# A change to a kernel

A Trainium2 kernel in raw Bass. Each change is traced through the code before it is run; then its result is given, and at the end why.

## The inputs

From the reference program:

~~~python
kernel_name = 'mk_gnn_preln_d2_gnn_r32_72d554'
~~~

The reference program's inputs, by name, type and shape:

~~~text
x: float32 [3125, 256]
src: int32 [53125]
dst: int32 [53125]
edge_attr_64: float32 [53125, 64]
L0_gnn_W1: float32 [64, 256]
L0_gnn_b1: float32 [256]
L0_gnn_W2: float32 [256, 256]
L0_gnn_b2: float32 [256]
L0_gnn_U1: float32 [512, 256]
L0_gnn_c1: float32 [256]
L0_gnn_U2: float32 [256, 256]
L0_gnn_c2: float32 [256]
L1_gnn_W_in: float32 [256, 256]
L1_gnn_b_in: float32 [256]
L1_gnn_W_out: float32 [256, 256]
L1_gnn_b_out: float32 [256]
~~~

## The kernel

This version passes the check below. Parts that the changes do not touch are left out, as marked.

~~~python
import concourse.bass as bass
from concourse import mybir
from contextlib import ExitStack
FP32 = mybir.dt.float32
FP16 = mybir.dt.float16
BF16 = mybir.dt.bfloat16
FP8 = mybir.dt.float8e4
I32 = mybir.dt.int32
U32 = mybir.dt.uint32
ALU = mybir.AluOpType
ACT = mybir.ActivationFunctionType
AX = mybir.AxisListType
N_NODES = 3125
N_EDGES = 53125
D = 256
R = 64
P = 125
NT = N_NODES // P
EC = N_EDGES // P
NSTEPS = 6
EPS = 1e-5
WIN = 128
GW = 1
# ... lines 24 to 42 left out
BATCH = 4
NB = (PATCHES + BATCH - 1) // BATCH
RING = 3
LAG = 33
SL = 5
# ... lines 48 to 54 left out
CH = 5
NCHUNK = NT // CH
LOW = 2048.0
WIDE = 112
PARTS = ((0, WIDE), (WIDE, P))
LAND = 16 * len(PARTS)
def move(eng, to, of, landed):
    for a, b in PARTS:
        eng.dma_start(to[a:b], of[a:b]).then_inc(landed, 16)
class Link:
    def __init__(self, eng, sem):
        self.eng, self.sem, self.n = eng, sem, 0
    def __call__(self, ins):
        self.n += 1
        ins.then_inc(self.sem, 1)
        self.eng.wait_ge(self.sem, self.n)
# ... lines 71 to 90 left out
def prepare(nc, t, x, src, dst, attr, in_order, h_dram, ids_dram, W1, b1, W2, b2):
    with ExitStack() as ctx:
        sb = lambda n, s, d: ctx.enter_context(nc.sbuf_tensor(n, s, d))
        sem = lambda n: ctx.enter_context(nc.semaphore(n))
# ... lines 95 to 101 left out
        after = sb("after", [CHK, (N_EDGES - 1) // CHK], I32)
# ... lines 103 to 120 left out
        made, chain, var_ready, std_ready, norm_ready, h_ready, h_out = (
            sem(n) for n in ("made", "prep_chain", "var_ready", "std_ready", "norm_ready", "h_ready", "h_out"))
        ids_copied, w_in, starts_set, rows_at, raw_floats, raw_turned = (
# ... lines 124 to 134 left out
        block = ctx.enter_context(nc.Block())
        @block.sync
        def _(sp):
            sp.dma_start(t.dst_i[:, :], dst.rearrange("(p c) -> p c", p=P)).then_inc(ids_in, 16)
            sp.dma_start(here[:, :], dst[0:N_EDGES - 1].rearrange("(p c) -> p c", p=CHK)).then_inc(next_in, 16)
            sp.dma_start(after[:, :], dst[1:N_EDGES].rearrange("(p c) -> p c", p=CHK)).then_inc(next_in, 16)
            x_v = x.rearrange("(n p) d -> p n d", p=P)
            for c in range(CHUNKS):
                move(sp, xs[:, c * XC:(c + 1) * XC, :], x_v[:, c * XC:(c + 1) * XC, :], x_in[c])
            h_v = h_dram.rearrange("(n p) d -> p n d", p=P)
            for c in range(CHUNKS):
                sp.wait_ge(h_ready, c + 1)
                move(sp, h_v[:, c * XC:(c + 1) * XC, :], hs[:, c * XC:(c + 1) * XC, :], h_out)
            sp.wait_ge(h_out, LAND * CHUNKS)
            sp.wait_ge(ids_copied, 32)
            sort_sync(sp)
        @block.gpsimd
        def _(pool):
# ... lines 153 to 177 left out
        def _(pe):
            pe.wait_ge(made, 13)
            for b in range(NT):
                pe.wait_ge(hot_made, b + 2)
                last = nc.tensor.matmul(ps_hot[0:NT, 0:EC], pick[:, NT - 1 - b:2 * NT - 1 - b], hot[:, b, :],
                                        start=(b == 0), stop=(b == NT - 1))
            last.then_inc(histogram, 1)
            pe.wait_ge(groups_ready, 1)
            nc.tensor.matmul(ps[:, 0:1], t.before[0:NT, :], groups, start=True, stop=True).then_inc(ends_set, 1)
            pe.wait_ge(passed_ready, 1)
            for c in range(IDC):
                last = nc.tensor.matmul(ps_start[0:IDW, c:c + 1], passed[0:NT - 1, 1, c * IDW:(c + 1) * IDW], t.ones[0:NT - 1, 0:1],
                                        start=True, stop=True)
            last.then_inc(starts_set, 1)
            for k in range(2):
                last = nc.tensor.matmul(ps_row[:, k, 0:NG], t.ones[0:NT - 1, :], passed[0:NT - 1, k, :], start=True, stop=True)
            pe.wait_ge(falls_ready, 1)
            nc.tensor.matmul(ps_row[:, 1, NG:NG + 1], t.ones[0:CHK, :], falls[:, :], start=True, stop=True).then_inc(rows_set, 1)
            turn_ids(nc, pe, t, raw_f, ps_ids, raw_floats, raw_turned)
            sort_tensor(pe)
        @block.scalar
        def _(act):
            for odd in range(2):
                act.dma_start(t.w1[odd * R:(odd + 1) * R, :], W1).then_inc(w_in, 16)
            act.dma_start(t.w2[:, :, :], W2.rearrange("(m p) n -> p m n", p=128)).then_inc(w_in, 16)
            act.dma_start(t.b1c[:, :], b1.rearrange("(m p) -> p m", p=128), allow_slow_non_contiguous=True).then_inc(w_in, 16)
            act.dma_start(t.b2_all[:, :], b2.partition_broadcast(128)).then_inc(w_in, 16)
            for k, a in enumerate((src, dst)):
                act.dma_start(ids_dram[k].rearrange("(o n) -> o n", o=1), a.rearrange("(o n) -> o n", o=1)).then_inc(ids_copied, 16)
            for c in range(CHUNKS):
                at = slice(c * XC, (c + 1) * XC)
                act.wait_ge(var_ready, c + 1)
                nc.scalar.activation(rstd[:, at], nmr[:, at], ACT.Sqrt).then_inc(std_ready, 1)
                act.wait_ge(norm_ready, c + 1)
                for n in range(c * XC, (c + 1) * XC):
                    last = nc.scalar.activation(hs[:, n, :], xs[:, n, :], ACT.Relu, bias=nmr[:, n:n + 1],
                                                scale=rstd[:, n:n + 1])
                last.then_inc(h_ready, 1)
                if c == 2:
                    act.wait_ge(rows_set, 1)
                    nc.scalar.copy(t.group_bucket[:, :], ps_row[:, 0, 0:NG]).then_inc(bucket_set, 1)
                    nc.scalar.copy(t.group_bucket_i[:, :], ps_row[:, 0, 0:NG])
            act.wait_ge(w_in, 5 * 16)
        @block.vector
        def _(dve):
# ... lines 223 to 285 left out
def edge_sort(nc, t, ctx, src, attr, in_order, ids_dram, order_known, raw, raw_f, ps_ids, raw_in, raw_floats, raw_turned):
    sb = lambda n, s, d: ctx.enter_context(nc.sbuf_tensor(n, s, d))
    sem = lambda n: ctx.enter_context(nc.semaphore(n))
# ... lines 289 to 303 left out
    ids_in, chain, filled, passed, counted, totals, all_scattered, ids_copied = (
# ... lines 305 to 310 left out
    def sync(sp):
# ... lines 312 to 316 left out
        with sp.If(sp.value_load(t.unsorted[0:1, 0:1], min_val=0, max_val=N_EDGES) > 0):
# ... lines 318 to 325 left out
            for k in range(2):
                sp.dma_start(ids_dram[k].rearrange("(o n) -> o n", o=1), in_order[k].rearrange("(o n) -> o n", o=1)).then_inc(ids_copied, 16)
            sp.wait_ge(ids_copied, 32)
    def gpsimd(pool):
        pool.memset(t.gate_cell[:, :], 0.0).then_inc(passed, 1)
        def scatter(q, turn):
# ... lines 332 to 334 left out
            for s in range(SLOT):
                at = slot_pos[:, q, s:s + 1].bitcast(U32)
                for to, what in zip(in_order, (slot_src[:, q, s:s + 1], slot_dst[:, q, s:s + 1], attrs[:, q, s, :])):
                    to = to if len(to.shape) == 2 else to.rearrange("(n o) -> n o", o=1)
# ... lines 339 to 341 left out
        with pool.If(pool.value_load(t.unsorted[0:1, 0:1], min_val=0, max_val=N_EDGES) > 0):
# ... lines 343 to 348 left out
            pool.sem_inc(all_scattered, 1)
            gather_ids(pool, t, raw, in_order[0:2], raw_in)
    def tensor(pe):
        pe.wait_ge(order_known, 1)
        with pe.If(pe.value_load(t.unsorted[0:1, 0:1], min_val=0, max_val=N_EDGES) > 0):
            pe.wait_ge(counted, 1)
            nc.tensor.matmul(ps[:, 0:NPATCH], t.before[0:P, :], cnt[:, :], start=True, stop=True)
            nc.tensor.matmul(ps[:, 128:128 + NPATCH], t.ones[0:P, :], cnt[:, :], start=True, stop=True).then_inc(totals, 1)
            turn_ids(nc, pe, t, raw_f, ps_ids, raw_floats, raw_turned, 1)
    def vector(dve):
        v = nc.vector
        def fill(c, q, turn, landed):
# ... lines 361 to 363 left out
            v.tensor_copy(slot_src[:, q, :], src_i[:, bass.ds(c * SLOT, SLOT)]).then_inc(chain, 1)
            v.tensor_copy(slot_dst[:, q, :], t.dst_i[:, bass.ds(c * SLOT, SLOT)]).then_inc(chain, 1)
            v.tensor_copy(slot_pos[:, q, :], pos_i[:, bass.ds(c * SLOT, SLOT)]).then_inc(filled, 1)
        dve.wait_ge(order_known, 1)
        with dve.If(dve.value_load(t.unsorted[0:1, 0:1], min_val=0, max_val=N_EDGES) > 0):
# ... lines 369 to 375 left out
            with dve.Fori(0, NPATCH) as b:
                v.tensor_scalar(hot[:, :], patch[:, :], t.cols[0:P, bass.ds(b, 1)], None, ALU.is_equal).then_inc(chain, 1)
                dve.wait_ge(chain, b * 2 + (n1 + 1))
                v.tensor_reduce(cnt[:, bass.ds(b, 1)], hot[:, :], AX.X, ALU.add).then_inc(chain, 1)
                dve.wait_ge(chain, b * 2 + (n1 + 2))
            link.n = n1 + 2 * NPATCH
            dve.sem_inc(counted, 1)
# ... lines 383 to 388 left out
            with dve.Fori(0, NPATCH) as b:
                v.tensor_scalar(hot[:, :], patch[:, :], t.cols[0:P, bass.ds(b, 1)], None, ALU.is_equal).then_inc(chain, 1)
                dve.wait_ge(chain, b * 4 + (n2 + 1))
                v.tensor_tensor_scan(rank[:, :], hot[:, :], zeros[:, :], base[:, bass.ds(b, 1)], ALU.add, ALU.add).then_inc(chain, 1)
                dve.wait_ge(chain, b * 4 + (n2 + 2))
                v.tensor_tensor(hot[:, :], hot[:, :], rank[:, :], ALU.mult).then_inc(chain, 1)
                dve.wait_ge(chain, b * 4 + (n2 + 3))
                v.tensor_tensor(pos[:, :], pos[:, :], hot[:, :], ALU.add).then_inc(chain, 1)
                dve.wait_ge(chain, b * 4 + (n2 + 4))
# ... lines 398 to 406 left out
            dve.wait_ge(chain, link.n + 2 * NCH)
# ... lines 408 to 412 left out
        self.n, self.half, self.slot = slots * k + c, (slots // ring) * k + c // ring, c % ring
        self.deep, self.round = c % slots, k + c // slots
def need(eng, sem, value):
    if not isinstance(value, int) or value > 0:
        eng.wait_ge(sem, value)
# ... lines 418 to 430 left out
def split_row(nc, link, t, parts, row, work):
    v = nc.vector
    hi, rest = work[:, 0, :], work[:, 1, :]
    acc = work[:, 2, :]
    link(v.tensor_copy(parts[:, :], row[:, :]))
    link(v.tensor_copy(hi, parts[:, :]))
    link(v.tensor_scalar(acc, hi, t.ident[0:3, 0:1], None, ALU.mult))
    link(v.tensor_tensor(rest, row[:, :], hi, ALU.subtract))
    link(v.tensor_copy(parts[:, :], rest))
    link(v.tensor_copy(hi, parts[:, :]))
    link(v.scalar_tensor_tensor(out=acc, in0=hi, scalar=t.ident[0:3, 1:2], in1=acc, op0=ALU.mult, op1=ALU.add))
    link(v.tensor_tensor(rest, rest, hi, ALU.subtract))
    link(v.scalar_tensor_tensor(out=acc, in0=rest, scalar=t.ident[0:3, 2:3], in1=acc, op0=ALU.mult, op1=ALU.add))
    link(v.tensor_copy(parts[:, :], acc))
def edge_messages(nc, t, h_dram, attr, attr_in_order, U1, c1, U2, c2, Win, bin_):
    with ExitStack() as ctx:
        sb = lambda n, s, d: ctx.enter_context(nc.sbuf_tensor(n, s, d))
        pb = lambda n, s: ctx.enter_context(nc.psum_tensor(n, s, FP32))
        sem = lambda n: ctx.enter_context(nc.semaphore(n))
        w1, w2, b1c = t.w1, t.w2, t.b1c
        at = sb("attr_tile", [128, 2, NW, R], FP32)
# ... lines 452 to 459 left out
        psT = pb("psT", [128, 512])
# ... lines 461 to 465 left out
        (chain, opened, turned, copied, up_done, hid_ready, half_done, gate_done, seeded, gate_ready,
         msg_ready, high_ready, low_ready, hot_ready, sum_done, sum_added) = (sem("m_" + n) for n in names)
        rec_in = [sem("rec_in0"), sem("rec_in1")]
        hg_in = [sem(f"hg_in{q}") for q in range(DEEP)]
        DEPTH = 4
        LOADS = NW * 16
        block = ctx.enter_context(nc.Block())
        @block.sync
        def _(sp):
            def loads(attr):
                def step(back):
# ... lines 477 to 480 left out
                    for j in range(NW):
                        row = sp.value_load(t.group_row[0:1, bass.ds(g.n * NW + j, 1)], min_val=0, max_val=N_EDGES - GRP)
                        sp.dma_start(at[:, g.slot, j, :], attr[bass.ds(row, WIN), :]).then_inc(rec_in[g.slot], 16)
# ... lines 484 to 491 left out
            sp.dma_start(t.c2_all[:, :], c2.partition_broadcast(128)).then_inc(t.w_node, 16)
            sp.dma_start(t.wi[:, :, :], Win.rearrange("(m p) n -> p m n", p=128)).then_inc(t.w_node, 16)
            sp.dma_start(t.bir[:, :], bin_.partition_broadcast(3)).then_inc(t.w_node, 16)
            sp.dma_start(t.bi_all[:, :], bin_.partition_broadcast(128)).then_inc(t.w_node, 16)
        @block.gpsimd
        def _(pool):
            for n in range(TURNS):
                if n >= DEEP:
                    pool.wait_ge(msg_ready, n - DEEP + 1)
                for j in range(n * NW, (n + 1) * NW):
                    pool.indirect_dma_start(
                        out=hg[:, n % DEEP, j % NW, :], out_offset=None, in_=h_dram[:, :],
                        in_offset=bass.IndirectOffsetOnAxis(ap=t.src_of[:, j:j + 1].bitcast(U32), axis=0)
                    ).then_inc(hg_in[n % DEEP], 16)
        @block.tensor
        def _(pe):
# ... lines 508 to 525 left out
            def step(back):
                g = back(0)
                if g is not None:
                    pe.wait_ge(rec_in[g.slot], g.half * LOADS + LOADS)
# ... lines 530 to 533 left out
                    last.then_inc(turned, 1)
# ... lines 535 to 540 left out
                if g is not None:
                    pe.wait_ge(copied, g.n + 1)
# ... lines 543 to 560 left out
        def _(act):
# ... lines 562 to 568 left out
            def step(back):
                g = back(0)
                if g is not None:
                    act.wait_ge(turned, g.n + 1)
                    need(act, up_done, g.n - 1)
                    nc.scalar.copy(rT[:, g.slot, :], psT[:, 0:2 * WIN]).then_inc(copied, 1)
                g = back(3)
                if g is not None:
                    act.wait_ge(msg_ready, g.n + 1)
                    need(act, sum_done, (g.n - 1) * NW)
                    nc.scalar.mul(msg_hi[:, g.slot, :, 0:D], msg[:, :, :], MSG_SCALE / 2).then_inc(high_ready, 1)
# ... lines 580 to 587 left out
                if g is not None:
                    need(act, msg_ready, g.n)
                    for half, done in enumerate((half_done, gate_done)):
                        at = slice(2 * half, 2 * half + 2)
                        act.wait_ge(done, g.n + 1)
                        nc.scalar.activation(gate[:, at, :], psG[:, at, :], ACT.Tanh, scale=0.5).then_inc(gate_ready, 1)
# ... lines 594 to 597 left out
        def _(dve):
# ... lines 599 to 608 left out
            def step(back):
                g4 = back(4)
                if g4 is not None:
                    _, buckets = nc.values_load_multi_w_load_instructions(
# ... lines 613 to 617 left out
                if g is not None:
                    dve.wait_ge(high_ready, g.n + 1)
                    v.scalar_tensor_tensor(out=msg_lo[:, g.slot, :, :], in0=msg[:, :, :], scalar=MSG_SCALE / 2,
                                           in1=msg_hi[:, g.slot, :, 0:D], op0=ALU.mult, op1=ALU.subtract).then_inc(low_ready, 1)
# ... lines 622 to 640 left out
def node_stage(nc, t, y_dram, ids_dram):
    with ExitStack() as ctx:
        sb = lambda n, s, d: ctx.enter_context(nc.sbuf_tensor(n, s, d))
        pb = lambda n, s: ctx.enter_context(nc.psum_tensor(n, s, FP32))
        sem = lambda n: ctx.enter_context(nc.semaphore(n))
# ... lines 646 to 674 left out
        psT = pb("psT1", [128, 2, 512])
# ... lines 676 to 683 left out
        (chain, scaled_u, turned_, copied, up_done, hid_ready, down_done, base_set, base_ready, x1_ready,
         var_ready, std_ready, norm_ready, h2_ready, turned2, copied2, in_done, act_ready, acc_ready,
         high_ready, rest_ready, low_ready, stored) = (sem("n_" + n) for n in names)
        names = ["made", "split_ready", "summed", "starts_ready", "rows_set", "rows_ready", "raw_in", "raw_floats", "raw_turned",
                 "raw_placed", "squared", "norms", "norm_set", "b_split"]
        (made, split_ready, summed, starts_ready, rows_set, rows_ready, raw_in, raw_floats, raw_turned,
         raw_placed, squared, norms, norm_set, b_split) = (sem("q_" + n) for n in names)
# ... lines 691 to 700 left out
        block = ctx.enter_context(nc.Block())
        @block.sync
        def _(sp):
            for p in range(NP):
                sp.wait_ge(acc_ready, p + 1)
                move(sp, y_v[:, tiles(p), :], t.acc[:, tiles(p), :], stored)
            sp.wait_ge(stored, LAND * NP)
        @block.gpsimd
        def _(pool):
# ... lines 710 to 713 left out
            for s in range(STEPS):
                if s < NP:
                    pool.tensor_tensor(t.x1[:, tiles(s), :], t.x1[:, tiles(s), :], t.h[:, tiles(s), :], ALU.add).then_inc(base_set, 1)
# ... lines 717 to 727 left out
                if p >= 0:
                    pool.wait_ge(rest_ready, p + 1)
                    pool.tensor_scalar(t.term[0][:, tiles(p), D:2 * D], rest[:, 0:len(PAIRS[p]), :], LOW, None, ALU.mult).then_inc(low_ready, 1)
        @block.tensor
        def _(pe):
            pe.wait_ge(t.w_node, 16 * NODE_LOADS)
            for s in range(STEPS):
                if s < NP:
                    for n in PAIRS[s]:
                        if n > 1:
                            pe.wait_ge(copied, n - 1)
                        for m in range(4):
                            of = t.h[:, n, m * 128:(m + 1) * 128] if m < 2 else t.sums[:, n, (m - 2) * 128:(m - 1) * 128]
                            last = nc.tensor.transpose(psT[:, n % 2, m * P:(m + 1) * P], of, t.ident[0:P, 0:P])
                        last.then_inc(turned_, 1)
# ... lines 743 to 753 left out
                if 0 <= p < NP:
                    if p == 0:
                        pe.wait_ge(scaled_u, 1)
                    pe.wait_ge(copied, PAIRS[p][-1] + 1)
# ... lines 758 to 780 left out
                if 0 <= p < NP:
                    pe.wait_ge(hid_ready, p + 1)
                    if p > 0:
                        pe.wait_ge(x1_ready, p)
# ... lines 785 to 798 left out
                if 0 <= p < NP:
                    if p == 0:
                        pe.wait_ge(b_split, 1)
# ... lines 802 to 810 left out
        def _(act):
            act.wait_ge(t.w_node, 16 * NODE_LOADS)
            for s in range(STEPS):
                p = s - OUT
                if p >= 0:
                    act.wait_ge(in_done, p + 1)
                    if p > 0:
                        act.wait_ge(acc_ready, p)
                    nc.scalar.activation(sg[:, 0:len(PAIRS[p]), :], psY[0:P, 0:len(PAIRS[p]), :], ACT.Silu).then_inc(act_ready, 1)
                if s < NP:
                    for i, n in enumerate(PAIRS[s]):
                        act.wait_ge(turned_, n + 1)
                        if s > 1 and i == 0:
                            act.wait_ge(up_done, s - 1)
                        nc.scalar.copy(catT[:, s % 2, :, i * P:(i + 1) * P],
                                       psT[:, n % 2, 0:4 * P].rearrange("p (m c) -> p m c", m=4)).then_inc(copied, 1)
# ... lines 827 to 847 left out
                if p >= 0:
                    act.wait_ge(acc_ready, p + 1)
                    nc.scalar.copy(t.term[0][:, tiles(p), 0:D], t.acc[:, tiles(p), :]).then_inc(high_ready, 1)
        @block.vector
        def _(dve):
# ... lines 853 to 860 left out
            v.tensor_tensor(split.rearrange("p (b q) -> p b q", q=PPT), deg[:, :].rearrange("p (b o) -> p b o", o=1).to_broadcast([P, NT, PPT]),
                            in_patch[:, :].rearrange("p (o q) -> p o q", o=1).to_broadcast([P, NT, PPT]), ALU.mult).then_inc(split_ready, 1)
# ... lines 863 to 866 left out
            dve.sem_inc(b_split, 1)
# ... lines 868 to 914 left out
            for s in range(STEPS):
                p = s - OUT
                if p >= 0:
                    at, n = tiles(p), len(PAIRS[p])
                    dve.wait_ge(act_ready, p + 1)
                    v.tensor_scalar(t.acc[:, at, :], sg[:, 0:n, :], t.scale[0:P, 0:1], None, ALU.mult).then_inc(acc_ready, 1)
                p = s - DOWN
                if 0 <= p < NP:
# ... lines 923 to 925 left out
                    v.tensor_tensor(t.x1[:, at, :], t.x1[:, at, :], psV[0:P, 0:len(PAIRS[p]), :], ALU.add).then_inc(x1_ready, 1)
                    dve.wait_ge(x1_ready, p + 1)
# ... lines 928 to 961 left out
                if p >= 0:
                    at, n = tiles(p), len(PAIRS[p])
                    dve.wait_ge(high_ready, p + 1)
                    if p > 0:
# ... lines 966 to 972 stand in the diff
        term, acc = t.term, t.acc
        low = sb("low_sum", [P, SL, D], FP32)
        rest = low
        val = sb("val", [P, SL, D], FP32)
        cols_rep = sb("cols_rep", [128, 128, BATCH], FP16)
        hot_part = sb("hot_part", [128, RING, 128, BATCH], FP16)
        hot_key = sb("hot_key", [128, RING, 128, BATCH], FP16)
        pieces = [[(b, max(q * BATCH, b * PPT), min((q + 1) * BATCH, (b + 1) * PPT))
                   for b in range(q * BATCH // PPT, (min((q + 1) * BATCH, PATCHES) - 1) // PPT + 1)] for q in range(NB)]
        piece_at = [sum(len(p) for p in pieces[:q]) for q in range(NB + 1)]
        filled = sb("counts_filled", [P, piece_at[NB]], FP32)
# ... lines 984 to 989 stand in the diff
         made, hot_ready, window_done, taken, full_set, full_all, crowd_set, chain) = (sem("f_" + n) for n in names)
        one = lambda a: a.rearrange("p (o d) -> p o d", o=1)
        batch_of = lambda w: w // BATCH
# ... lines 993 to 999 stand in the diff
                with eng.Fori(1, NT // SL) as k:
                    for n in range(SL):
                        do(i, Turn(k, n, SL), at)
        @block.gpsimd
        def _(pool):
            pool.iota(cols_rep[:, :, :], pattern=[[1, 128], [0, BATCH]], base=0, channel_multiplier=0,
                      allow_small_or_imprecise_dtypes=True).then_inc(made, 1)
            pool.memset(t.counts[:, :, N_NODES:CW], 0.0).then_inc(made, 1)
# ... lines 1008 to 1013 stand in the diff
                pe_at = t.counts[0:P, b, k * P:k * P + 128]
                return nc.tensor.matmul(ps[b % SL][:, 0:2 * D], pe_at, term[n][:, k, :], start=(k == 0), stop=(k == NT - 1))
            pe.wait_ge(made, 3)
            for w in range(PATCHES + LAG):
                if w < PATCHES:
# ... lines 1019 to 1023 left out
                    last = nc.tensor.matmul(ps_count[q % 2][:, j * KEYS5:(j + 1) * KEYS5], hot_part[:, q % RING, :, j],
# ... lines 1025 to 1027 left out
                if w >= LAG:
                    b, k = divmod(w - LAG, NT)
                    if k == 0:
                        pe.wait_ge(taken, batch_of(b * PPT + PPT - 1) + 1)
                        if b >= SL:
                            pe.wait_ge(val_ready, b - SL + 1)
# ... lines 1034 to 1036 left out
            def step(odd, at):
                for n in range(NT):
                    pe.wait_ge(val_ready, at + (n - SL + 1))
                    for k in range(NT):
                        if n == 0:
# ... lines 1042 to 1049 stand in the diff
                act.wait_ge(window_done, q + 1)
                for s, (b, w0, w1) in enumerate(pieces[q]):
                    bucket = t.counts[0:P, b, 0:N_NODES].rearrange("p (k c l) -> p k c l", k=NT, l=Q5)
                    j0, n = w0 - q * BATCH, w1 - w0
                    last = nc.scalar.activation(
                        bucket[:, :, w0 - b * PPT:w1 - b * PPT, :],
                        ps_count[q % 2][0:P, j0 * KEYS5:(j0 + n) * KEYS5].rearrange("p (j k l) -> p k j l", k=NT, l=Q5), ACT.Copy,
                        accum_out=filled[:, piece_at[q] + s:piece_at[q] + s + 1], saturate=False)
                last.then_inc(taken, 1)
            def lower(i, tile, q, n):
                act.wait_ge(product, n + 1)
                need(act, val_ready, n - SL + 1)
                nc.scalar.activation(low[:, q, :], ps[q][0:P, D:2 * D], ACT.Copy,
                                     scale=t.inv_deg[:, 1, i, tile]).then_inc(low_ready, 1)
            def upper(i, tile, q, n):
                act.wait_ge(val_ready, n + 1)
                nc.scalar.copy(term[(i + 1) % 2][:, tile, 0:D], one(val[:, q, :])).then_inc(high_ready, 1)
            def remainder(i, tile, q, n):
                act.wait_ge(rest_ready, n + 1)
                nc.scalar.mul(term[(i + 1) % 2][:, tile, D:2 * D], one(rest[:, q, :]), LOW).then_inc(term_ready, 1)
            last_at = done_at(NT - 1)
            for q in range(last_at + 7):
                if q < NB:
                    take(q)
                for b in range(NT):
                    for after, do in ((1, lower), (3, upper), (6, remainder)):
                        if q == done_at(b) + after:
                            do(0, slice(b, b + 1), b % SL, b)
# ... lines 1078 to 1087 stand in the diff
            link = Link(dve, chain)
            def hot(q):
                if q >= RING:
                    dve.wait_ge(window_done, q - RING + 1)
                for to, of in ((hot_part, t.patch_part), (hot_key, t.patch_key)):
                    n = 128 if to is hot_part else KEYS5
                    last = v.tensor_tensor(to[:, q % RING, 0:n, :], cols_rep[:, 0:n, :],
                                           of[:, q * BATCH:(q + 1) * BATCH].rearrange("p (o j) -> p o j", o=1).to_broadcast([128, n, BATCH]),
                                           ALU.is_equal)
                last.then_inc(hot_ready, 1)
            def value(i, tile, q, n):
                dve.wait_ge(low_ready, n + 1)
                need(dve, acc_ready, n - SL + 1)
                v.scalar_tensor_tensor(out=val[:, q, :], in0=ps[q][0:P, 0:D], scalar=t.inv_deg[:, 0, i, tile],
                                       in1=low[:, q, :], op0=ALU.mult, op1=ALU.add).then_inc(val_ready, 1)
            def residue(i, tile, q, n):
                if i < NSTEPS - 1:
                    dve.wait_ge(high_ready, n + 1)
                    v.tensor_tensor(rest[:, q, :], val[:, q, :], term[(i + 1) % 2][:, tile, 0:D].rearrange("p o d -> p (o d)"),
                                    ALU.subtract).then_inc(rest_ready, 1)
                else:
                    dve.wait_ge(val_ready, n + 1)
                a = acc[:, tile, :]
                v.tensor_tensor(a, a, one(val[:, q, :]), ALU.add).then_inc(acc_ready, 1)
            dve.wait_ge(made, 3)
            last_at = done_at(NT - 1)
            for q in range(last_at + RING + 3):
# ... lines 1115 to 1119 left out
                for b in range(NT):
                    for after, do in ((RING, value), (RING + 2, residue)):
                        if q == done_at(b) + after:
                            do(0, slice(b, b + 1), b % SL, b)
# ... lines 1124 to 1128 left out
            link(v.tensor_tensor(fullest[:, 2:3], fullest[:, 2:3], fullest[:, 3:4], ALU.max))
            link(v.tensor_scalar(t.crowded[:, :], fullest[:, 2:3], 0.0, None, ALU.is_gt))
            def do(i, g, at):
                tile = bass.ds(g.n, 1)
# ... lines 1133 to 1140 stand in the diff
        acc = t.acc
        total = sb("total", [P, NT, D], FP32)
        rows = sb("rows", [128, 2, GW, D], FP32)
        idx = sb("row_idx", [128, 2, GW], I32)
# ... lines 1145 to 1150 stand in the diff
        next_in = [sem("e_next_in0"), sem("e_next_in1")]
        tiled = lambda a: a.rearrange("(n p) d -> p n d", p=P)
        block = ctx.enter_context(nc.Block())
        crowded = lambda eng: eng.If(eng.value_load(t.crowded[0:1, 0:1], min_val=0, max_val=1) > 0)
        @block.sync
        def _(sp):
            with crowded(sp):
                sp.dma_start(acc[:, :, :], tiled(y_dram)).then_inc(acc_in, 16)
                for i in range(NSTEPS):
                    def step(back):
                        g = back(0)
                        if g is None:
                            return
                        n = g.n + i * NG
                        need(sp, ids_ready, n - 1)
                        row = sp.value_load(t.group_row[0:1, bass.ds(g.n, 1)], min_val=0, max_val=N_EDGES - GRP)
                        sp.dma_start(idx_next[:, g.slot, :], ids_dram[0][bass.ds(row, GRP)].rearrange("(p j) -> p j", j=GW)
                                     ).then_inc(next_in[g.slot], 16)
                    pipeline(sp, NG, 0, step)
# ... lines 1170 to 1175 stand in the diff
                pool.memset(t.gate_cell[:, :], 0.0).then_inc(passed, 1)
                for i in range(NSTEPS):
                    def step(back):
                        g = back(0)
                        if g is None:
                            return
                        n = g.n + i * NG
                        need(pool, product, n - 1)
                        pool.wait_ge(ids_ready, n + 1)
                        if i > 0 and isinstance(g.n, int):
                            pool.wait_ge(stored, 16 * i)
                        pool.wait_ge(passed, n + 1)
                        pool.tensor_tensor(t.gate_cell[:, 1:2], t.gate_cell[:, 0:1], t.gate_cell[:, 0:1], ALU.add).then_inc(passed, 1)
                        for j in range(GW):
                            pool.indirect_dma_start(
                                out=rows[:, g.slot, j, :], out_offset=None, in_=(term_dram if i else y_dram)[:, :],
                                in_offset=bass.IndirectOffsetOnAxis(ap=idx[:, g.slot, j:j + 1].bitcast(U32), axis=0)
                            ).then_inc(rows_in[g.slot], 16)
                    pipeline(pool, NG, 0, step)
        landed = lambda i, g: (g.half + i * (NG // 2)) * (16 * GW)
        @block.tensor
        def _(pe):
            with crowded(pe):
                for i in range(NSTEPS):
                    def step(back):
                        g = back(0)
                        if g is None:
                            return
                        n = g.n + i * NG
                        pe.wait_ge(rows_in[g.slot], landed(i, g) + 16 * GW)
                        pe.wait_ge(hot_ready, n + 1)
                        need(pe, added, n - 1 + (i + 1) if not isinstance(n, int) or n > 1 else 0)
                        for j in range(GW):
                            last = nc.tensor.matmul(ps[g.slot][0:P, 0:D], hot[:, g.slot, j, :], rows[:, g.slot, j, :],
# ... lines 1210 to 1215 stand in the diff
            with crowded(dve):
                for i in range(NSTEPS):
                    if i > 0:
                        dve.wait_ge(stored, 16 * i)
                    v.memset(total[:, :, :], 0.0).then_inc(added, 1)
                    def step(back):
                        g = back(0)
                        if g is not None:
                            n = g.n + i * NG
                            need(dve, rows_in[g.slot], landed(i, g))
                            dve.wait_ge(next_in[g.slot], (g.half + i * (NG // 2)) * 16 + 16)
                            v.tensor_copy(idx[:, g.slot, :], idx_next[:, g.slot, :]).then_inc(ids_ready, 1)
                            need(dve, product, n - 1)
                            v.tensor_tensor(hot[:, g.slot, :, :], t.cols[:, 0:P].rearrange("p (o c) -> p o c", o=1).to_broadcast([128, GW, P]),
                                            t.local_of[:, bass.ds(g.n * GW, GW)].rearrange("p (j o) -> p j o", o=1).to_broadcast([128, GW, P]),
                                            ALU.is_equal).then_inc(hot_ready, 1)
                        g = back(1)
                        if g is not None:
# ... lines 1234 to 1238 left out
                            v.tensor_tensor(at_b, at_b, ps[g.slot][0:P, 0:D].rearrange("p (o d) -> p o d", o=1), ALU.add).then_inc(added, 1)
                    pipeline(dve, NG, 1, step)
                    dve.wait_ge(added, (i + 1) * (NG + 1))
                    v.tensor_tensor(total[:, :, :], total[:, :, :],
                                    t.inv_deg[:, 0, i, :].rearrange("p (n o) -> p n o", o=1).to_broadcast([P, NT, D]),
                                    ALU.mult).then_inc(term_ready, 1)
                    dve.wait_ge(term_ready, i + 1)
                    if i == 0:
                        dve.wait_ge(acc_in, 16)
                    else:
# ... lines 1249 to 1254 stand in the diff
                                   src[:, u // 2, (u % 2) * 128:(u % 2 + 1) * 128], ident[0:P, 0:P])
    return last
def turned(psT, out):
# ... lines 1258 to 1338 stand in the diff
    dram = lambda n, s: nc.dram_tensor(n, s, FP32).ap()
    h_dram = dram("h_nodes", [N_NODES, D])
    in_order = (nc.dram_tensor("src_in_order", [N_EDGES], I32).ap(), nc.dram_tensor("dst_in_order", [N_EDGES], I32).ap(),
                dram("attr_in_order", [N_EDGES, R]))
    ids_dram = [nc.dram_tensor(n, [N_EDGES], I32).ap() for n in ("edge_src", "edge_dst")]
    y_dram = dram("y_nodes", [N_NODES, D])
    term_dram = dram("gathered_term", [N_NODES, D])
    t = Tables()
    with ExitStack() as ctx:
        keep = lambda scope: (lambda n, s, d: scope.enter_context(nc.sbuf_tensor(n, s, d)))
        sb = keep(ctx)
        t.ident = sb("ident", [128, 128], FP32)
        t.ones_h = sb("ones_h", [128, 128], BF16)
# ... lines 1352 to 1355 left out
        t.scale = sb("scale", [128, 2], FP32)
        t.inv_deg = sb("inv_deg", [P, 2, NSTEPS, NT], FP32)
        t.crowded = sb("crowded", [128, 1], I32)
# ... lines 1359 to 1361 left out
        t.x1 = sb("x1", [P, NT, D], FP32)
        t.acc = sb("acc", [P, NT, D], FP32)
        t.term = [sb("term0", [P, NT, 2 * D], FP16)]
        t.group_row = sb("group_row", [128, NG], I32)
        t.local_of = sb("local_of", [128, NG * GW], FP32)
        t.chunk_in = [ctx.enter_context(nc.semaphore(f"chunk_in{c}")) for c in range(NCHUNK)]
        with ExitStack() as nodes:
            sb = keep(nodes)
            t.before = sb("before", [128, 128], FP32)
            t.ones = sb("ones", [128, 128], FP32)
# ... lines 1372 to 1390 left out
            t.w_node = nodes.enter_context(nc.semaphore("w_node"))
            t.h = sb("h", [P, NT, D], FP32)
            with ExitStack() as edges:
                sb = keep(edges)
                t.dst_i = sb("dst_i", [P, EC], I32)
                t.dst_f = sb("dst_f", [P, EC], FP32)
                t.cols_i = sb("cols_i", [128, COLS], I32)
                t.cols_all = sb("cols_all", [128, COLS], FP32)
# ... lines 1399 to 1410 stand in the diff
    import numpy as _np
    import concourse.bacc as _bacc
    from concourse import mybir as _mybir
# ... lines 1414 to 1427 left out
~~~

## The check

Each version is built for the chip and then run in the instruction-level simulator with its race detector on. The run must end, and the outputs must be finite and agree with the reference within bounds. A version can fail by a data race, a semaphore race, a deadlock, NaN or inf, wrong values, a read of memory that it has not written, or a refusal by the build. The simulator fills memory that was never written with NaN and refuses most reads of bytes that still belong to an earlier tile.

## Change 1, to the kernel above

~~~diff
--- before.py
+++ after.py
@@ -966,7 +966,7 @@
                         dve.wait_ge(low_ready, p)
                     v.tensor_tensor(rest[:, 0:n, :], t.acc[:, at, :], t.term[0][:, at, 0:D], ALU.subtract).then_inc(rest_ready, 1)
             dve.wait_ge(low_ready, NP)
-def diffusion(nc, t):
+def diffusion(nc, t, Wout, bout, out):
     with ExitStack() as ctx:
         sb = lambda n, s, d: ctx.enter_context(nc.sbuf_tensor(n, s, d))
         sem = lambda n: ctx.enter_context(nc.semaphore(n))
@@ -984,6 +984,15 @@
         fullest = sb("fullest", [128, 4], FP32)
         ps = [ctx.enter_context(nc.psum_tensor(f"ps_term{i}", [128, 512], FP32)) for i in range(SL)]
         ps_count = [ctx.enter_context(nc.psum_tensor(f"ps_count{i}", [128, 512], FP32)) for i in range(2)]
+        result = term[0].bitcast(FP32)
+        bo_all = sb("bo_all", [128, D], FP32)
+        dT = hot_part[:, :, :, :].rearrange("p r c j -> p (r c j)")[:, 0:8 * P].bitcast(FP32).rearrange("p (s m c) -> p s m c", s=2, m=2)
+        w_out, x1_ready, turned3, copied3, out_done, result_ready, stored = (
+            sem("r_" + n) for n in ("w_out", "x1_ready", "turned", "copied", "out_done", "result_ready", "stored"))
+        psD = ps_count[0][:, :].rearrange("p (s m c) -> p s m c", s=2, m=2)
+        psO = ps_count[1][:, :].rearrange("p (s d) -> p s d", s=2)
+        LAST = (NSTEPS - 1) * NT
+        PARCELS = ((0, 5), (5, 10), (10, 15), (15, 20), (20, 24), (24, NT))
         names = ["product", "low_ready", "val_ready", "high_ready", "rest_ready", "term_ready", "acc_ready",
                  "made", "hot_ready", "window_done", "taken", "full_set", "full_all", "crowd_set", "chain"]
         (product, low_ready, val_ready, high_ready, rest_ready, term_ready, acc_ready,
@@ -993,7 +1002,7 @@
         done_at = lambda b: batch_of(b * NT + NT - 1 + LAG)
         block = ctx.enter_context(nc.Block())
         def later(eng, do):
-            for i in range(1, NSTEPS):
+            for i in range(1, NSTEPS - 1):
                 at = i * NT
                 for n in range(SL):
                     do(i, Turn(0, n, SL), at)
@@ -1008,6 +1017,17 @@
             pool.memset(fullest[:, :], 0.0).then_inc(made, 1)
             pool.wait_ge(full_set, 1)
             pool.partition_all_reduce(fullest[:, 1:2], fullest[:, 0:1], 128, bass.bass_isa.ReduceOp.max).then_inc(full_all, 1)
+            pool.wait_ge(w_out, 32)
+            pool.tensor_tensor(t.x1[:, :, :], t.x1[:, :, :], bo_all[0:P, :].rearrange("p (o d) -> p o d", o=1).to_broadcast([P, NT, D]),
+                               ALU.add).then_inc(x1_ready, 1)
+        @block.sync
+        def _(sp):
+            sp.dma_start(t.wo[:, :, :], Wout.rearrange("(m p) n -> p m n", p=128)).then_inc(w_out, 16)
+            sp.dma_start(bo_all[:, :], bout.partition_broadcast(128)).then_inc(w_out, 16)
+            for a, b in PARCELS:
+                sp.wait_ge(result_ready, b)
+                move(sp, out.rearrange("(n p) d -> p n d", p=P)[:, a:b, :], result[:, a:b, :], stored)
+            sp.wait_ge(stored, LAND * len(PARCELS))
         @block.tensor
         def _(pe):
             def spread(n, b, k):
@@ -1042,8 +1062,32 @@
                             pe.wait_ge(term_ready, at + (k + 1 - NT))
                         last = spread(odd, n, k)
                     last.then_inc(product, 1)
+                    if at == LAST:
+                        turn_out(n - 1)
+                        multiply_out(n - 2)
+            def turn_out(n):
+                if n >= 0:
+                    pe.wait_ge(acc_ready, LAST + n + 1)
+                    if n > 0:
+                        pe.wait_ge(copied3, n)
+                    for m in range(2):
+                        last = nc.tensor.transpose(psD[:, n % 2, m, 0:P], acc[:, n, m * 128:(m + 1) * 128], t.ident[0:P, 0:P])
+                    last.then_inc(turned3, 1)
+            def multiply_out(n):
+                if n >= 0:
+                    if n == 0:
+                        pe.wait_ge(w_out, 32)
+                    pe.wait_ge(copied3, n + 1)
+                    if n > 0:
+                        pe.wait_ge(result_ready, n)
+                    for m in range(2):
+                        last = nc.tensor.matmul(psO[0:P, n % 2, :], dT[:, n % 2, m, :], t.wo[:, m, :], start=(m == 0), stop=(m == 1))
+                    last.then_inc(out_done, 1)
             for i in range(1, NSTEPS):
                 step(i % 2, i * NT)
+            turn_out(NT - 1)
+            multiply_out(NT - 2)
+            multiply_out(NT - 1)
         @block.scalar
         def _(act):
             def take(q):
@@ -1078,10 +1122,17 @@
             def do(i, g, at):
                 tile = bass.ds(g.n, 1)
                 lower(i, tile, g.slot, g.n + at)
-                if i < NSTEPS - 1:
-                    upper(i, tile, g.slot, g.n + at)
-                    remainder(i, tile, g.slot, g.n + at)
+                upper(i, tile, g.slot, g.n + at)
+                remainder(i, tile, g.slot, g.n + at)
             later(act, do)
+            for n in range(NT + 1):
+                if n < NT:
+                    lower(NSTEPS - 1, slice(n, n + 1), n % SL, LAST + n)
+                if n > 0:
+                    act.wait_ge(turned3, n)
+                    if n > 2:
+                        act.wait_ge(out_done, n - 2)
+                    nc.scalar.activation(dT[:, (n - 1) % 2, :, :], psD[:, (n - 1) % 2, :, 0:P], ACT.Copy, scale=t.scale[:, 1:2]).then_inc(copied3, 1)
         @block.vector
         def _(dve):
             v = nc.vector
@@ -1133,8 +1184,17 @@
                 value(i, tile, g.slot, g.n + at)
                 residue(i, tile, g.slot, g.n + at)
             later(dve, do)
-            dve.wait_ge(acc_ready, NSTEPS * NT)
-def gathered_diffusion(nc, t, y_dram, term_dram, ids_dram):
+            for n in range(NT + 2):
+                if n < NT:
+                    value(NSTEPS - 1, slice(n, n + 1), n % SL, LAST + n)
+                    residue(NSTEPS - 1, slice(n, n + 1), n % SL, LAST + n)
+                if n == 2:
+                    dve.wait_ge(x1_ready, 1)
+                    dve.wait_ge(term_ready, LAST)
+                if n > 1:
+                    dve.wait_ge(out_done, n - 1)
+                    v.tensor_tensor(result[:, n - 2, :], t.x1[:, n - 2, :], psO[0:P, (n - 2) % 2, :], ALU.add).then_inc(result_ready, 1)
+def gathered_diffusion(nc, t, y_dram, term_dram, ids_dram, out):
     with ExitStack() as ctx:
         sb = lambda n, s, d: ctx.enter_context(nc.sbuf_tensor(n, s, d))
         sem = lambda n: ctx.enter_context(nc.semaphore(n))
@@ -1145,6 +1205,14 @@
         idx_next = sb("row_idx_next", [128, 2, GW], I32)
         hot = sb("hot_row", [128, 2, GW, P], FP32)
         ps = [ctx.enter_context(nc.psum_tensor(f"ps_gather{i}", [128, 512], FP32)) for i in range(2)]
+        acc_c = t.acc[:, :, :].rearrange("p (c n) d -> p c n d", n=CH)
+        x1_c = t.x1[:, :, :].rearrange("p (c n) d -> p c n d", n=CH)
+        dT = sb("dT_all", [128, 2, 2 * CH * P], FP32)
+        psT = ctx.enter_context(nc.psum_tensor("psT3", [128, 3, 512], FP32))
+        psO = ctx.enter_context(nc.psum_tensor("psO", [128, 3, 512], FP32))
+        out_c = lambda c: out.rearrange("(c n p) d -> c p n d", n=CH, p=P)[c]
+        turned_, copied, out_done, res_ready, out_stored = (
+            sem("o_" + n) for n in ("turned", "copied", "out_done", "res_ready", "stored"))
         names = ["chain", "acc_in", "ids_ready", "hot_ready", "product", "added", "term_ready", "stored", "passed"]
         chain, acc_in, ids_ready, hot_ready, product, added, term_ready, stored, passed = (sem("e_" + n) for n in names)
         rows_in = [sem("rows_in0"), sem("rows_in1")]
@@ -1170,6 +1238,10 @@
                     sp.wait_ge(term_ready, i + 1)
                     sp.dma_start(tiled(term_dram), total[:, :, :]).then_inc(stored, 16)
                 sp.wait_ge(stored, 16 * NSTEPS)
+                for c in range(NCHUNK):
+                    sp.wait_ge(res_ready, c + 1)
+                    move(sp, out_c(c), x1_c[:, c, :, :], out_stored)
+                sp.wait_ge(out_stored, LAND * NCHUNK)
         @block.gpsimd
         def _(pool):
             with crowded(pool):
@@ -1210,6 +1282,27 @@
                                                     start=(j == 0), stop=(j == GW - 1))
                         last.then_inc(product, 1)
                     pipeline(pe, NG, 0, step)
+                pe.wait_ge(chain, NSTEPS)
+                for c in range(NCHUNK + 1):
+                    if c < NCHUNK:
+                        if c > 0:
+                            pe.wait_ge(copied, c)
+                        turn_chunk(nc, psT, acc_c[:, c, :, :], t.ident).then_inc(turned_, 1)
+                    if c > 0:
+                        pe.wait_ge(copied, c)
+                        if c > 1:
+                            pe.wait_ge(res_ready, c - 1)
+                        multiply_chunk(nc, psO, dT[:, (c - 1) % 2, :], t.wo).then_inc(out_done, 1)
+        @block.scalar
+        def _(act):
+            with crowded(act):
+                for c in range(NCHUNK):
+                    act.wait_ge(turned_, c + 1)
+                    if c > 1:
+                        act.wait_ge(out_done, c - 1)
+                    for of, to in turned(psT, dT[:, c % 2, :]):
+                        last = nc.scalar.activation(to, of, ACT.Copy, scale=t.scale[:, 1:2])
+                    last.then_inc(copied, 1)
         @block.vector
         def _(dve):
             v = nc.vector
@@ -1249,6 +1342,11 @@
                         dve.wait_ge(chain, i)
                     v.tensor_tensor(acc[:, :, :], acc[:, :, :], total[:, :, :], ALU.add).then_inc(chain, 1)
                     dve.wait_ge(chain, i + 1)
+                for c in range(NCHUNK):
+                    dve.wait_ge(out_done, c + 1)
+                    for of, to in products(psO, x1_c[:, c, :, :]):
+                        last = v.tensor_tensor(to, to, of, ALU.add)
+                    last.then_inc(res_ready, 1)
 def turn_chunk(nc, psT, src, ident):
     for u in range(2 * CH):
         last = nc.tensor.transpose(psT[:, u // 4, (u % 4) * P:(u % 4 + 1) * P],
@@ -1258,81 +1356,17 @@
     full = 2 * CH // 4
     return [(psT[:, 0:full, 0:4 * P], out[:, 0:full * 4 * P].rearrange("p (b c) -> p b c", b=full)),
             (psT[:, full, 0:(2 * CH - 4 * full) * P], out[:, full * 4 * P:2 * CH * P])]
-def multiply_chunk(nc, psO, xT, w, ones, bias_parts):
+def multiply_chunk(nc, psO, xT, w):
     for n in range(CH):
         to = psO[0:P, n // 2, (n % 2) * D:(n % 2 + 1) * D]
         for m in range(2):
             u = 2 * n + m
-            nc.tensor.matmul(to, xT[:, u * P:(u + 1) * P], w[:, m, :], start=(m == 0), stop=False)
-        last = nc.tensor.matmul(to, ones[0:3, 0:P], bias_parts[:, :], start=False, stop=True)
+            last = nc.tensor.matmul(to, xT[:, u * P:(u + 1) * P], w[:, m, :], start=(m == 0), stop=(m == 1))
     return last
 def products(psO, tiles):
     even = CH // 2
     return [(psO[0:P, 0:even, :].rearrange("p b (h d) -> p (b h) d", h=2), tiles[:, 0:2 * even, :]),
             (psO[0:P, even:even + 1, 0:D], tiles[:, 2 * even:CH, :])]
-def node_output(nc, t, Wout, bout, out):
-    with ExitStack() as ctx:
-        sb = lambda n, s, d: ctx.enter_context(nc.sbuf_tensor(n, s, d))
-        pb = lambda n, s: ctx.enter_context(nc.psum_tensor(n, s, FP32))
-        sem = lambda n: ctx.enter_context(nc.semaphore(n))
-        wo = sb("wo", [128, 2, D], FP32)
-        bor = sb("bor", [3, D], FP32)
-        bow = sb("bow", [3, 3, D], FP32)
-        bop = sb("bop", [3, D], BF16)
-        acc = t.acc[:, :, :].rearrange("p (c n) d -> p c n d", n=CH)
-        x1 = t.x1[:, :, :].rearrange("p (c n) d -> p c n d", n=CH)
-        dT = sb("dT", [128, 2, 2 * CH * P], FP32)
-        psT = pb("psT3", [128, 3, 512])
-        psO = pb("psO", [128, 3, 512])
-        names = ["w_in", "b_split", "chain", "turned", "copied", "out_done", "res_ready"]
-        w_in, b_split, chain, turned_, copied, out_done, res_ready = (sem("o_" + n) for n in names)
-        stored = sem("out_stored")
-        block = ctx.enter_context(nc.Block())
-        rows = lambda a, c: a.rearrange("(c n p) d -> c p n d", n=CH, p=P)[c]
-        @block.sync
-        def _(sp):
-            sp.dma_start(wo[:, :, :], Wout.rearrange("(m p) n -> p m n", p=128)).then_inc(w_in, 16)
-            for c in range(NCHUNK):
-                sp.wait_ge(res_ready, c + 1)
-                move(sp, rows(out, c), x1[:, c, :, :], stored)
-            sp.wait_ge(stored, LAND * NCHUNK)
-        @block.tensor
-        def _(pe):
-            for c in range(NCHUNK + 1):
-                if c < NCHUNK:
-                    if c > 0:
-                        pe.wait_ge(copied, c)
-                    turn_chunk(nc, psT, acc[:, c, :, :], t.ident).then_inc(turned_, 1)
-                if c > 0:
-                    if c == 1:
-                        pe.wait_ge(w_in, 4 * 16)
-                        pe.wait_ge(b_split, 1)
-                    pe.wait_ge(copied, c)
-                    if c > 1:
-                        pe.wait_ge(res_ready, c - 1)
-                    multiply_chunk(nc, psO, dT[:, (c - 1) % 2, :], wo, t.ones_h, bop).then_inc(out_done, 1)
-        @block.scalar
-        def _(act):
-            for r in range(3):
-                act.dma_start(bor[r:r + 1, :], bout.rearrange("(o n) -> o n", o=1)).then_inc(w_in, 16)
-            for c in range(NCHUNK):
-                act.wait_ge(turned_, c + 1)
-                if c > 1:
-                    act.wait_ge(out_done, c - 1)
-                for of, to in turned(psT, dT[:, c % 2, :]):
-                    last = nc.scalar.activation(to, of, ACT.Copy, scale=t.scale[:, 1:2])
-                last.then_inc(copied, 1)
-        @block.vector
-        def _(dve):
-            link = Link(dve, chain)
-            dve.wait_ge(w_in, 4 * 16)
-            split_row(nc, link, t, bop, bor, bow)
-            dve.sem_inc(b_split, 1)
-            for c in range(NCHUNK):
-                dve.wait_ge(out_done, c + 1)
-                for of, to in products(psO, x1[:, c, :, :]):
-                    last = nc.vector.tensor_tensor(to, to, of, ALU.add)
-                last.then_inc(res_ready, 1)
 class Tables:
     pass
 def gnn_kernel(nc, x, src, dst, attr, W1, b1, W2, b2, U1, c1, U2, c2, Win, bin_, Wout, bout, out):
@@ -1399,12 +1433,12 @@
                 prepare(nc, t, x, src, dst, attr, in_order, h_dram, ids_dram, W1, b1, W2, b2)
             edge_messages(nc, t, h_dram, attr, in_order[2], U1, c1, U2, c2, Win, bin_)
             node_stage(nc, t, y_dram, ids_dram)
+        t.wo = keep(ctx)("wo", [128, 2, D], FP32)
         with ExitStack() as graph:
             t.counts = graph.enter_context(nc.sbuf_tensor("counts", [128, NT, CW], FP8))
             t.term.append(graph.enter_context(nc.sbuf_tensor("term1", [P, NT, 2 * D], FP16)))
-            diffusion(nc, t)
-        gathered_diffusion(nc, t, y_dram, term_dram, ids_dram)
-        node_output(nc, t, Wout, bout, out)
+            diffusion(nc, t, Wout, bout, out)
+        gathered_diffusion(nc, t, y_dram, term_dram, ids_dram, out)
 _INS = ["x", "src", "dst", "edge_attr_64", "L0_gnn_W1", "L0_gnn_b1", "L0_gnn_W2", "L0_gnn_b2", "L0_gnn_U1", "L0_gnn_c1",
         "L0_gnn_U2", "L0_gnn_c2", "L1_gnn_W_in", "L1_gnn_b_in", "L1_gnn_W_out", "L1_gnn_b_out"]
 def kernel(**inputs):
~~~

### Trace

1. Hunks in order.
 - `diffusion` gains `Wout, bout, out`.
 - New views: `result` over `term[0]`, `dT` over `hot_part`, `psD`/`psO` over the two `ps_count` banks. New tile `bo_all`; seven `r_` semaphores.
 - `later` stops at step 4.
 - Pool adds `bo_all` into `t.x1`. A sync queue loads `t.wo` and stores `result`.
 - PE gets `turn_out`/`multiply_out`; ACT and DVE get unrolled last steps. `dve.wait_ge(acc_ready, NSTEPS * NT)` goes.
 - `gathered_diffusion` gets its own output stage under `crowded`, with `dT_all`, `psT3`, `psO`.
 - `multiply_chunk` loses its bias matmul; `node_output` goes; `t.wo` moves to `ctx`.

2. Views. `term0` is [125, 25, 512] FP16, so the FP32 view is [125, 25, 256], which fits `result[:, n - 2, :]`. `hot_part` has 3·128·4 = 1536 FP16 per partition; `0:8 * P` takes 1000, or 500 FP32 = 2·2·125, matching s, m, c. `psD` is 2·2·128 = 512 FP32 and `psO` 2·256 = 512, one bank each. The shapes agree.

3. Is `term[0]` still in use when `result` lands? Step i reads `term[i % 2]` and writes `term[(i + 1) % 2]`. The last step, 5, reads `term[1]`; step 4 is the last reader of `term[0]` and step 3 its last writer. Before the first result, DVE waits `term_ready` ≥ LAST = 125, which is 25 increments for each of steps 0 to 4, and `out_done` ≥ 1, which PE raises after all step 4 matmuls. The Trainium skill's TensorE page says MATMULs complete in program order. Step 5 has no `upper` or `remainder`, so ACT does not write it again. Closed.

4. Is `hot_part` free when ACT writes `dT`? The histogram matmuls precede step 5 on PE, and ACT waits `turned3`. Each DVE write of `hot_part` was consumed by PE behind `hot_ready`. Copy k goes to slot k % 2; its old reader is `multiply_out(k - 2)`, whose count is k - 1. With k = n - 1 the wait is `out_done` ≥ n - 2, the same count. First reuse: n = 3, k = 2, wait 1. Last: n = 25, k = 24, wait 23. Closed.

5. Both slots of `psD` share a bank, and so do those of `psO`; the Trainium skill's PSUM page makes any two engines on one bank and quadrant a collision. Could `turn_out(n)` write slot 1 while ACT reads slot 0? It waits `copied3` ≥ n, so every earlier copy is done: n = 1 waits 1, n = 24 waits 24. ACT reads only after `turned3`. On `psO`, `multiply_out(n)` waits `result_ready` ≥ n, and DVE waits `out_done` n + 1 before reading tile n. At n = 0 the old readers of `ps_count` were ACT's `take` calls, which PE waited for through `taken`. No overlap remains. Each group runs start to stop before another opens, so clearing the bank's bits loses no partial sum.

6. Can the unrolled tail deadlock?
 - PE trip 0: product 126. ACT `lower` 0, DVE `value` and `residue` 0, so `acc_ready` 126.
 - PE trip 1: product 127, then `turn_out(0)` needs `acc_ready` 126, present. ACT at n = 1 does `lower` 1, then copy 0 on `turned3` 1.
 - PE trip 2: product 128; `turn_out(1)` needs `acc_ready` 127 and `copied3` 1; `multiply_out(0)` needs `copied3` 1 and `w_out` 32. DVE at n = 2 does value 2 and residue 2, then waits `out_done` 1.
 - Middle, trip 12: `turn_out(11)` needs residue 11 from DVE trip 11. That trip ends with result 9, needing `out_done` 10 from PE trip 11. `multiply_out(10)` needs `copied3` 11, from ACT trip 11, and `result_ready` 10, from DVE trip 11. All lie earlier.
 - End: `turn_out(24)` needs `acc_ready` 150; ACT n = 25 copies tile 24; `multiply_out(23)` needs 24 copies and 23 results; DVE n = 25 takes result 23; `multiply_out(24)` needs 24 results; DVE n = 26 ends. Every wait has an earlier producer.

7. Do `low` and `val` slots survive the switch from Fori to slices? Numbers run on as LAST + n, and LAST % 5 = 0, so slots n % SL agree. `lower` needs `val_ready` LAST + n - 4, as in the loop. The `rest = low` slot of step 4 is read by ACT's own `remainder`, whose `term_ready` PE waits for up to 125 at n = 0 of step 5, before the `product` that `lower` waits for. In `residue` the else branch waits `val_ready`. Closed.

8. Pool and loads. Both `w_out` DMAs raise 16 and every wait is for the full 32. `bo_all` is loaded on all partitions before Pool reads it. Pool touches SBUF only, as the PSUM page requires. DVE waits `x1_ready` before using `x1`. `PARCELS` ends at 25; two parts times six parcels give the final `stored` wait. That wait also stands in for the removed `acc_ready` wait: the last store needs result 24, which needs residue 24.

9. The crowded branch. PE waits `chain` ≥ 6, one increment per step, before turning `acc`. PSUM: 2 + 3 + 3 = 8 banks, exactly the limit. Chunk 2's ACT copy waits `out_done` 1; chunk 4's waits 3; `multiply_chunk` for chunk 4 waits `copied` 5 and `res_ready` 4. `x1` already holds the bias and was not overwritten by `diffusion`, whose sum went to `result`, so adding there is right. The earlier stores to `out` landed before the previous block ended. ACT evaluates the same `t.crowded`. Closed.

10. Space in `diffusion`. Listed bytes: `x1`, `acc`, `term0`, `term1` 102400; `counts`, with CW at least 3128, 78200; `low`, `val` 10240; `cols_rep` and the hot tiles 7168; `inv_deg` 1200. That is 199208. New: 2048 + 1024 = 3072, giving 202280, against about 212992 usable on the SBUF page. `group_row`, `local_of`, patch tables and all the other tiles, such as `ident`, `ones_h`, `filled` and `fullest`, share the other 10.7 KB. The value of `NG` and the declarations of the patch tables and some others are left out, so the exact margin cannot be formed; no printed line exceeds it.

11. Weighing. Values are the same sum with the bias in FP32 instead of a split. The riskiest new access is DVE's write of `result` over `term[0]`, closed by `dve.wait_ge(term_ready, LAST)` together with `out_done`. What remains is the narrow space margin and the builder's treatment of a bitcast on a tensor handle. The forecast is a pass.

Verdict before the run: it passes the check (chance of passing: 83 in 100).

### Result

The version passed the check. It also gave the right result on a Trainium2 chip.

## Why change 1 passed

A near version failed with a data race:

~~~text
PsumBankConflict: PSUM bank conflict (core 0): PE WRITE(ps_count0) and the earlier Activation READ(ps_count0) both use PSUM bank 5, partitions 0-31, and nothing orders them: the earlier instruction is Activation instruction #1584 and engine PE is only synchronized with Activation instructions through #1583.
Prior Instruction I-13155 : ACT Activation wait:S[r_turned]>=1 out=[dt.float32@hot_part_set:[[768, 128], [1, 250]]] in=[dt.float32@ps_count0_set:[[512, 128], [128, 2], [1, 125]], 0, dt.float32@scale_set+1:[[2, 128], [1, 1]], 0] func=ActivationFunctionType.Copy  update:S[r_copied]++1
[cut]
~~~

From that version to this one:

~~~diff
--- before.py
+++ after.py
@@ -1069,6 +1069,6 @@
                 if n >= 0:
                     pe.wait_ge(acc_ready, LAST + n + 1)
-                    if n > 1:
-                        pe.wait_ge(copied3, n - 1)
+                    if n > 0:
+                        pe.wait_ge(copied3, n)
                     for m in range(2):
                         last = nc.tensor.transpose(psD[:, n % 2, m, 0:P], acc[:, n, m * 128:(m + 1) * 128], t.ident[0:P, 0:P])
@@ -1079,6 +1079,6 @@
                         pe.wait_ge(w_out, 32)
                     pe.wait_ge(copied3, n + 1)
-                    if n > 1:
-                        pe.wait_ge(result_ready, n - 1)
+                    if n > 0:
+                        pe.wait_ge(result_ready, n)
                     for m in range(2):
                         last = nc.tensor.matmul(psO[0:P, n % 2, :], dT[:, n % 2, m, :], t.wo[:, m, :], start=(m == 0), stop=(m == 1))
~~~

Each two-slot buffer fills one PSUM bank. `psD` is all 512 FP32 of `ps_count[0]` and `psO` all of `ps_count[1]`, so alternating `n % 2` separates columns, not banks. The rule, from the Trainium skill's PSUM page and repeated by the message: two engines on one bank and quadrant must be ordered, whatever the columns.

In this version `turn_out(n)` waits `copied3` ≥ n, so ACT has finished every earlier copy before PE writes the bank again; `turn_out(1)` waits 1. ACT reads only after `turned3`. `multiply_out(n)` likewise waits `result_ready` ≥ n, and DVE reads after `out_done`.

The near version waited `copied3` ≥ n - 1 from n = 2 only, the count for buffers in two separate banks. There `turn_out(1)` had no copy wait. The message shows the first copy, `wait:S[r_turned]>=1`, reading `ps_count0` while a PE write to it in bank 5, partitions 0-31, was synchronized with ACT through #1583 only, one instruction short. The PE writer is likely the transpose of `turn_out(1)`. The near version has the same slip on `psO`: its `multiply_out(1)` has no wait for DVE's first result. The message shown does not report that one.

The trace in hindsight. The forecast was right. Step 5 decided it: it put both slots in one bank and counted `copied3` ≥ n and `result_ready` ≥ n. Step 11 named the `result` write over `term[0]` the riskiest access; the near run failed at the `psD` bank, which step 5 had closed. Step 10 rested on left-out declarations; its listed 202280 bytes recount correctly, and the result settles that the kernel fits. It also settles the bitcast doubt of step 11. The reported results do not say whether the crowded branch of step 9 was taken, so that branch rests on its counts.

To carry over: when two alternating slots are views into one PSUM bank and quadrant, check that the writing engine waits for the other engine's latest read of that bank, count n, not for the read of the same slot two trips back, count n - 1.
